# A change to a kernel

A Trainium2 kernel in raw Bass. Each change is traced through the code before it is run; then its result is given, and at the end why.

## The inputs

The reference program's inputs, by name, type and shape:

~~~text
x: float32 [2, 2048, 512]
ctx_1024: float32 [2, 154, 512]
itok_BxS2_4_31999: int32 [2, 154]
ctxb_2048x64: float32 [2, 154, 64]
mask_BxS2_ik0: int32 [2, 154]
L0_xattn_A: float32 [64, 64]
L0_xattn_Bmat: float32 [512, 64]
L0_xattn_Cmat: float32 [64, 512]
L0_xattn_W_in: float32 [512, 512]
L0_xattn_b_in: float32 [512]
L0_xattn_W_qkv: float32 [1536, 512]
L0_xattn_b_qkv: float32 [1536]
L0_xattn_W_o: float32 [512, 512]
L0_xattn_b_o: float32 [512]
L0_xattn_W_prog: float32 [512, 64]
L0_xattn_b_prog: float32 [512]
L0_xattn_g1: float32 [512]
L0_xattn_beta1: float32 [512]
L0_xattn_g2: float32 [512]
L0_xattn_beta2: float32 [512]
L1_xattn_Wq: float32 [512, 1024]
L1_xattn_bq: float32 [1024]
L1_xattn_Wk: float32 [512, 1024]
L1_xattn_bk: float32 [1024]
L1_xattn_Wv: float32 [512, 1024]
L1_xattn_bv: float32 [1024]
L1_xattn_Wo: float32 [1024, 512]
L1_xattn_bo: float32 [512]
L1_xattn_gamma: float32 [512]
L1_xattn_beta: float32 [512]
~~~

## The kernel

This version passes the check below. Parts that the changes do not touch are left out, as marked.

~~~python
from collections import Counter
from contextlib import ExitStack
import concourse.bass as bass
from concourse import mybir
F32 = mybir.dt.float32
F32R = mybir.dt.float32r
I32 = mybir.dt.int32
ALU = mybir.AluOpType
ACT = mybir.ActivationFunctionType
AX_X = mybir.AxisListType.X
P = 128
D = 512
KC = D // P
BATCH, SEQ = 2, 2048
TOKENS = BATCH * SEQ
BLOCK = 512
TILES = BLOCK // P
NBLK = TOKENS // BLOCK
BLK_PER_BATCH = SEQ // BLOCK
SLOTS = 2 * TILES
KEYS = 154
MAIN = P
REM = KEYS - MAIN
GAP = 32
CW = 2 * MAIN + 2 * GAP
HD = 64
PAIRW = 2 * KEYS
SECOND = MAIN + GAP
PW = SECOND + KEYS
STATE = 64
EPS = 1e-5
SCALE = 1.0 / 8.0
MASKED = 3.0e38
NO_KEY = 2.0e38
CHUNK = 16
CHUNKS = SEQ // CHUNK
ROUNDS = 2
SETTLED = 2.0 ** -18
def load_row(row):
    return row.rearrange("(a n) -> a n", a=1).broadcast_to([P, row.shape[0]])
PREV, CUR, NEXT = -1, 0, 1
def layer0_items(first=False, last=False):
    out = []
    a = lambda *x: out.append(x)
    steps = TILES * KC
    q_at = {8: 0, 10: 1, 12: 2, 14: 3}
    for g in range(steps):
        t, u = divmod(g, KC)
        tail = (CUR, t - 1) if t else (PREV, TILES - 1)
        has_tail = t > 0 or not first
        if g == 0 and not last:
            for j in range(TILES - 1):
                a("LD", NEXT, j)
        if g + 1 < steps:
            a("S", CUR, g + 1)
        elif not last:
            a("S", NEXT, 0)
        if not last:
            if g < TILES - 1:
                a("LN", NEXT, g)
            if g == 5:
                a("LN", NEXT, TILES - 1)
            if g == 2:
                a("XT", NEXT, 1)
            if g == 6:
                a("XT", NEXT, 3)
            if g in q_at:
                a("Q", NEXT, q_at[g])
        if has_tail and u == 1:
            a("WO", *tail)
        if has_tail and u == 3:
            a("YT", *tail)
        a("PT", CUR, g)
        if has_tail and u == 0:
            a("OT", *tail)
        if not last:
            if g == 1:
                a("XT", NEXT, 0)
            if g == 3:
                a("XT", NEXT, 2)
        a("PV", CUR, g)
        if u == 3:
            a("ON", CUR, t)
        if has_tail and u == 3:
            a("U", *tail)
            a("ST", *tail)
        if g == 3 and not last:
            a("LD", NEXT, TILES - 1)
    return out
def layer0_start():
    out = [("LD", NEXT, j) for j in range(TILES)]
    for j in range(TILES):
        out += [("LN", NEXT, j), ("XT", NEXT, j)]
    return out + [("Q", NEXT, c) for c in range(KC)] + [("S", NEXT, 0)]
def layer0_end():
    return [(k, CUR, TILES - 1) for k in ("OT", "WO", "YT", "U", "ST")]
def layer1_items(first=False, last=False):
    out = []
    a = lambda *x: out.append(x)
    pairs = 2 * KC
    steps = TILES * pairs
    ss_at, xt_at = {2: 0, 3: 1, 6: 2, 10: 3}, {4: 0, 7: 1, 8: 2, 11: 3}
    q_at = {g: c for c, g in enumerate((12, 14, 15, 18, 20, 22, 26, 28))}
    for g in range(steps):
        t, u = divmod(g, pairs)
        tail = (CUR, t - 1) if t else (PREV, TILES - 1)
        has_tail = t > 0 or not first
        if g == 0 and not last:
            for j in range(TILES - 1):
                a("LD", NEXT, j)
        if g + 1 < steps:
            a("S", CUR, g + 1)
        elif not last:
            a("S", NEXT, 0)
        if not last:
            if g in ss_at:
                a("SS", NEXT, ss_at[g])
            if g in xt_at:
                a("XT", NEXT, xt_at[g])
            if g in q_at:
                a("Q", NEXT, q_at[g])
        if u == 5:
            a("WO", CUR, 2 * t)
        if has_tail and u == 1:
            a("WO", tail[0], 2 * tail[1] + 1)
        a("PT", CUR, g)
        if u == 4:
            a("OT", CUR, 2 * t)
        if has_tail and u == 0:
            a("OT", tail[0], 2 * tail[1] + 1)
        a("PV", CUR, g)
        if u % KC == 3:
            a("ON", CUR, g // KC)
        if has_tail and u == 5:
            a("ST", *tail)
        if g == 5 and not last:
            a("LD", NEXT, TILES - 1)
    return out
def layer1_start():
    out = [("LD", NEXT, j) for j in range(TILES)]
    for j in range(TILES):
        out += [("SS", NEXT, j), ("XT", NEXT, j)]
    return out + [("Q", NEXT, c) for c in range(2 * KC)] + [("S", NEXT, 0)]
def layer1_end():
    return [("OT", CUR, 2 * TILES - 1), ("WO", CUR, 2 * TILES - 1), ("ST", CUR, TILES - 1)]
ALSO = {"SS": ("T",), "XT": ("T", "split"), "OT": ("T", "split"), "YT": ("T", "split"),
        "Q": ("G",), "U": ("G", "cat_read"), "WO": ("cat_read",)}
def counted(items, par):
    n = Counter()
    for kind, rel, idx in items:
        n[kind] += 1
        n.update(ALSO.get(kind, ()))
        if kind in ("LD", "ST"):
            n[kind, TILES * ((par + rel) % 2) + idx] += 1
    return n
class Item:
    def __init__(self, kind, blk, par, idx, seen, per=None, trip=0):
        self.kind, self.blk, self.par, self.idx = kind, blk, par, idx
        self.seen, self.per, self.trip = Counter(seen), per or {}, trip
    def done(self, x):
        return self.seen[x] + (self.per[x] * self.trip if self.per.get(x) else 0)
    def side(self, x):
        assert self.per.get(x, 0) % 2 == 0
        return self.seen[x] % 2
    @property
    def batch(self):
        return self.blk // BLK_PER_BATCH
    @property
    def tile(self):
        return self.blk * TILES + self.idx
    @property
    def slot(self):
        return TILES * self.par + self.idx
def walk(eng, start, items, end):
    base = Counter()
    def straight(some, n, par):
        for kind, rel, idx in some:
            yield Item(kind, n + rel, (par + rel) % 2, idx, base)
            base.update(counted([(kind, rel, idx)], par))
    yield from straight(start, -1, 1)
    yield from straight(items(first=True), 0, 0)
    body = items()
    trips = (NBLK - 2) // 2
    per = counted(body, 1) + counted(body, 0)
    with eng.Fori(0, trips, 1) as i:
        seen = Counter(base)
        for half in range(2):
            n, par = 2 * i + (1 + half), (1 + half) % 2
            for kind, rel, idx in body:
                yield Item(kind, n + rel, (par + rel) % 2, idx, seen, per, i)
                seen.update(counted([(kind, rel, idx)], par))
    for x in per:
        base[x] += per[x] * trips
    yield from straight(items(last=True), NBLK - 1, (NBLK - 1) % 2)
    yield from straight(end, NBLK - 1, (NBLK - 1) % 2)
def after(eng, sem, value):
    if isinstance(value, int) and value <= 0:
        return
    eng.wait_ge(sem, value)
class Chain:
    def __init__(self, eng, sem):
        self.eng, self.sem, self.n = eng, sem, 0
    def then(self, ins):
        self.n += 1
        ins.then_inc(self.sem, 1)
        self.eng.wait_ge(self.sem, self.n)
def product(nc, out, stationary, moving, start, stop):
    (sh, sl), (mh, ml) = stationary, moving
    nc.tensor.matmul(out, sh, mh, start=start, stop=False)
    nc.tensor.matmul(out, sh, ml, start=False, stop=False)
    return nc.tensor.matmul(out, sl, mh, start=False, stop=stop)
def build(nc, a, y_dram):
    scratch = nc.dram_tensor("x1_dram", (TOKENS, D), F32, kind="Internal").ap()
    with ExitStack() as ctx:
        sb, sem = makers(nc, ctx)
        keep = dict(
# ... lines 217 to 220 left out
            bank=[ctx.enter_context(nc.psum_tensor(f"bank{i}", [P, 512], F32)) for i in range(8)],
# ... lines 222 to 246 left out
def makers(nc, ctx):
    sb = lambda name, shape, dt: ctx.enter_context(nc.sbuf_tensor(name, shape, dt))
    sem = lambda name: ctx.enter_context(nc.semaphore(name))
    return sb, sem
def attention_tensors(sb, tag, pairs):
    width = pairs * P
    return dict(
        pairs=pairs,
# ... lines 255 to 262 left out
def evacuate_keys(nc, bank, l, u, bias):
    for e, (main, rem) in enumerate(((0, MAIN), (KEYS + REM, KEYS))):
        rows = slice(HD * e, HD * e + HD)
        nc.scalar.activation(l["kbd"][rows, :, u, main:main + MAIN],
                             bank[rows, 0:2 * MAIN].rearrange("p (b k) -> p b k", b=BATCH),
                             ACT.Identity, bias=bias[rows])
        last = nc.scalar.activation(l["kbd"][rows, :, u, rem:rem + REM],
                                    bank[rows, 2 * MAIN:CW].rearrange("p (b k) -> p b k", b=BATCH)[:, :, 0:REM],
                                    ACT.Identity, bias=bias[rows])
    return last
def evacuate_values(nc, bank, l, group, col):
    if group < BATCH:
        return nc.scalar.activation(l["vm"][:, group, col:col + D], bank[:], ACT.Copy)
    first = col // P
    for b in range(BATCH):
        for e in range(2):
            src = bank[GAP * b:GAP * b + REM, :].rearrange("p (u e d) -> p u e d", e=2, d=HD)[:, :, e, :]
            last = nc.scalar.activation(l["vr"][GAP * e:GAP * e + REM, b, first:first + D // P,
                                                HD * e:HD * e + HD], src, ACT.Copy)
    return last
def context_columns(group):
    return slice(group * MAIN, group * MAIN + (MAIN if group < BATCH else 2 * GAP))
def context_transposes(nc, bank, src, group, ident):
    w = MAIN if group < BATCH else 2 * GAP
    for k in range(KC):
        last = nc.tensor.transpose(bank[:, w * k:w * k + w], src[0:w, group, P * k:P * k + P], ident[0:w, 0:w])
    return last
def split_weight(nc, dve, l_pair, src, done):
    high, low = l_pair
    nc.vector.tensor_copy(high, src).then_inc(done[0], 1)
    done[1] += 1
    dve.wait_ge(done[0], done[1])
    nc.vector.tensor_tensor(low, src, high.bitcast(F32), ALU.subtract).then_inc(done[0], 1)
    done[1] += 1
def prepare_layer0(nc, ctx, sem, a, keep, l0):
    sb, _ = makers(nc, ctx)
    bank, ident = keep["bank"], keep["ident"]
    NQKV = 3 * KC
# ... lines 301 to 311 left out
    stats, mv = sb("ctx_stats", [P, 3, 6], F32), sb("ctx_mv", [P, 3, 2], F32)
    half, rstd = sb("ctx_minus_half", [P, 3], F32), sb("ctx_rstd", [P, 3], F32)
# ... lines 314 to 335 left out
    SMALL = 16 * 14
    block = ctx.enter_context(nc.Block())
    @block.sync
    def _(sp):
        sp.wait_ge(padded, 1)
        for b in range(BATCH):
            sp.dma_start(cx[:, b, :], a["ctx"][b, 0:MAIN, :]).then_inc(ctx_in, 16)
            sp.dma_start(cx[GAP * b:GAP * b + REM, 2, :], a["ctx"][b, MAIN:KEYS, :]).then_inc(ctx_in, 16)
        sp.dma_start(g1[:], load_row(a["g1"])).then_inc(row_in, 16)
        sp.dma_start(b1[:], load_row(a["beta1"])).then_inc(row_in, 16)
        wqkv = a["W_qkv"].rearrange("(m r p) n -> m p r n", p=P, r=KC)
        for m in (1, 2, 0):
            sp.dma_start(nat[:, KC * m:KC * m + KC, :], wqkv[m]).then_inc(w_in[m], 16)
        sp.dma_start(nat[:, NQKV:, :], a["W_o"].rearrange("(r p) n -> p r n", p=P)).then_inc(w_in[3], 16)
# ... lines 350 to 366 left out
        for n, (kind, i) in enumerate(jobs):
# ... lines 368 to 399 left out
    def _(pool):
        nc.gpsimd.memset(cx[0:2 * GAP, 2, :], 0.0).then_inc(padded, 1)
        nc.gpsimd.memset(bm[:], 0.0).then_inc(padded, 1)
        nc.gpsimd.memset(ppr[:], 0.0).then_inc(padded, 1)
        nc.gpsimd.memset(ident[:], 0.0).then_inc(pool_step, 1)
        nc.gpsimd.memset(half[:], -0.5).then_inc(pool_step, 1)
        pool.wait_ge(pool_step, 2)
        nc.gpsimd.affine_select(out=ident[:], in_=ident[:], compare_op=ALU.not_equal, fill=1.0, base=0,
                                pattern=[[-1, P]], channel_multiplier=1).then_inc(consts, 1)
        nc.gpsimd.memset(ones[:], 1.0).then_inc(consts, 1)
        nc.gpsimd.memset(l0["kbd"][:], 0.0).then_inc(zeroed, 1)
        nc.gpsimd.memset(l0["vr"][:], 0.0).then_inc(zeroed, 1)
        pool.wait_ge(ctx_stats, 1)
        nc.gpsimd.tensor_tensor(rstd[:], mv[:, :, 1], half[:], ALU.pow).then_inc(pool_step, 1)
        pool.wait_ge(pool_step, 3)
        for g in range(3):
            w = MAIN if g < BATCH else 2 * GAP
            nc.gpsimd.tensor_scalar(cxn[0:w, g, :], cx[0:w, g, :], mv[0:w, g, 0:1], rstd[0:w, g:g + 1],
                                    ALU.subtract, ALU.mult).then_inc(ctx_normed, 1)
        pool.wait_ge(ctx_normed, 3)
        nc.gpsimd.memset(keep["hu"][0:STATE, :, :], 0.0).then_inc(pool_step, 1)
        pool.wait_ge(pool_step, 4)
        nc.gpsimd.memset(keep["hu"][STATE:P, :, 0:1], 0.0)
    @block.vector
    def _(dve):
        step = Chain(dve, dve_step)
        step.then(nc.vector.memset(mv[:], 1.0))
        dve.wait_ge(ctx_in, 64)
        for g in range(3):
            w = MAIN if g < BATCH else 2 * GAP
            step.then(nc.vector.bn_stats(stats[0:w, g, :], cx[0:w, g, :]))
            step.then(nc.vector.bn_aggr(mv[0:w, g, :], stats[0:w, g, :]))
        nc.vector.tensor_scalar(mv[:, :, 1], mv[:, :, 1], EPS, None, ALU.add).then_inc(ctx_stats, 1)
        dve.wait_ge(row_in, 32)
        for r in rows_order:
            dve.wait_ge(w_in[r // KC], 16)
            step.then(nc.vector.tensor_tensor_reduce(out=product_out[:], in0=nat[:, r, :], in1=b1[:], scale=1.0,
                                                     scalar=0.0, op0=ALU.mult, op1=ALU.add,
                                                     accum_out=wb[:, r:r + 1]))
            nc.vector.tensor_tensor(nat[:, r, :], nat[:, r, :], g1[:], ALU.mult).then_inc(scaled, 1)
            if r == NQKV - 1:
                dve.wait_ge(small_in, SMALL)
                nc.vector.tensor_tensor(wbias[:, KC:], bqkv[:, KC:], wb[:, KC:], ALU.add).then_inc(biases, 1)
        step.then(nc.vector.tensor_tensor(wbias[:, 0:KC], bqkv[:, 0:KC], wb[:, 0:KC], ALU.add))
        nc.vector.tensor_scalar(l0["nbq"][:], wbias[:, 0:KC], -SCALE, None, ALU.mult)
        dve.wait_ge(consts, 2)
        dve.wait_ge(biases, 1)
        for k in range(KC):
            nc.vector.tensor_scalar(vb_wide[:, k, :], ones[:], wbias[:, 2 * KC + k:2 * KC + k + 1], None,
                                    ALU.mult).then_inc(vb_ready, 1)
        done = [split, 0]
        dve.wait_ge(drained, after_job["wT", KC - 1])
        split_weight(nc, dve, [w[:] for w in l0["wq"]], wt[:, 0], done)
        dve.wait_ge(drained, after_job["wT", NQKV + KC - 1])
        split_weight(nc, dve, [w[:] for w in l0["wo"]], wt[:, 3], done)
        dve.wait_ge(drained, after_job["mean", 0])
        for b in range(BATCH):
            nc.vector.tensor_scalar(mean_wide[:, b, :], ones[0:64, :], mean[:, b:b + 1], None,
                                    ALU.mult).then_inc(mean_ready, 1)
        dve.wait_ge(drained, after_job["wu", 0])
        for c in range(KC):
            ins = nc.vector.tensor_scalar(wug[:, c, :], wur[:, c, :], g2[:, c:c + 1], None, ALU.mult)
            step.then(ins)
        split_weight(nc, dve, [w[:] for w in l0["wu"]], wug[:], done)
        for b in range(BATCH):
            dve.wait_ge(drained, after_job["mod", b])
            nc.vector.tensor_tensor(l0["mod"][:, b, :], l0["mod"][:, b, :], bp[:], ALU.add)
        dve.wait_ge(drained, after_job["bo", 0])
        nc.vector.tensor_tensor(l0["bo"][:], l0["bo"][:], vbo[:], ALU.add)
# ... lines 469 to 471 left out
        for n, (kind, i) in enumerate(jobs):
# ... lines 473 to 526 left out
def scan_and_prepare_layer1(nc, ctx, sem, a, keep, l1):
    sb, _ = makers(nc, ctx)
    bank, ident, hu, aa = keep["bank"], keep["ident"], keep["hu"], keep["aa"]
    U = l1["pairs"]
    W = U * P
# ... lines 532 to 549 left out
    SMALL = 16 * (4 + 7)
    SCAN_STEPS = ROUNDS * CHUNK
    before = hu[:, :, 0:SEQ].rearrange("p b (c s) -> p b c s", s=CHUNK)
# ... lines 553 to 555 left out
    def _(sp):
        sp.dma_start(stq[:], a["Wq"].rearrange("(k p) n -> p k n", p=P)).then_inc(wq_in, 16)
        sp.dma_start(sto[:], a["Wo"].rearrange("(k p) n -> p k n", p=P)).then_inc(wo_in, 16)
        sp.wait_ge(padded, 1)
        for b in range(BATCH):
            sp.dma_start(cx[:, b, :], a["ctx"][b, 0:MAIN, :]).then_inc(small_in, 16)
            sp.dma_start(cx[GAP * b:GAP * b + REM, 2, :], a["ctx"][b, MAIN:KEYS, :]).then_inc(small_in, 16)
        sp.dma_start(stk[:], a["Wk"].rearrange("(k p) n -> p k n", p=P)).then_inc(wk_in, 16)
        for b in range(BATCH):
            sp.dma_start(mask_in[:, b, :], load_row(a["mask"][b])).then_inc(small_in, 16)
        sp.dma_start(bk[:], a["bk"].rearrange("(c p) -> p c", p=P), allow_slow_non_contiguous=True).then_inc(small_in, 16)
        sp.dma_start(bv[:], a["bv"].rearrange("(c p) -> p c", p=P), allow_slow_non_contiguous=True).then_inc(small_in, 16)
        sp.dma_start(l1["nbq"][:], a["bq"].rearrange("(c p) -> p c", p=P), allow_slow_non_contiguous=True).then_inc(small_in, 16)
        sp.dma_start(l1["bo"][:], load_row(a["bo"])).then_inc(small_in, 16)
        sp.dma_start(l1["gamma"][:], load_row(a["gamma"])).then_inc(small_in, 16)
        sp.wait_ge(split, 2)
        sp.dma_start(stq[:], a["Wv"].rearrange("(k p) n -> p k n", p=P)).then_inc(wv_in, 16)
        sp.dma_start(l1["beta"][:], load_row(a["beta"])).then_inc(wv_in, 16)
        sp.wait_ge(wv_in, 32)
    @block.gpsimd
    def _(pool):
        nc.gpsimd.memset(cx[0:2 * GAP, 2, :], 0.0).then_inc(padded, 1)
        nc.gpsimd.memset(ones[:], 1.0).then_inc(consts, 1)
        nc.gpsimd.memset(l1["kbd"][:], 0.0).then_inc(zeroed, 1)
        nc.gpsimd.memset(l1["vr"][:], 0.0).then_inc(zeroed, 1)
    @block.tensor
    def _(pe):
        def scan_step(t, s):
            for b in range(BATCH):
                pe.wait_ge(h_ready, BATCH * s + b + 1)
                nc.tensor.matmul(bank[b][0:STATE, 0:CHUNKS], aa[:], before[:, b, :, bass.ds(t, 1)],
                                 start=True, stop=True).then_inc(z_ready, 1)
# ... lines 588 to 591 left out
        pe.wait_ge(goods_ready, 1)
        nc.tensor.matmul(bank[2][0:1, 0:1], good[:], ones[0:STATE, 0:1], start=True, stop=True).then_inc(goods_summed, 1)
        pe.wait_ge(flag_ready, 1)
        unsettled = pe.value_load(flag[0:1, 0:1], min_val=0, max_val=1)
# ... lines 596 to 599 left out
        for n, (kind, i) in enumerate(jobs):
# ... lines 601 to 628 left out
    def _(act):
        def scan_step(t, s):
            for b in range(BATCH):
                act.wait_ge(z_ready, BATCH * s + b + 1)
                nc.scalar.activation(state[0:STATE, b, :, bass.ds(t, 1)], bank[b][0:STATE, 0:CHUNKS].unsqueeze(2),
                                     ACT.Silu).then_inc(h_ready, 1)
        act.sem_inc(h_ready, BATCH)
        for r in range(ROUNDS):
            with act.Fori(0, CHUNK - 1, 1) as t:
                scan_step(t, t + r * CHUNK)
            if r == ROUNDS - 1:
                act.wait_ge(ends_kept, 1)
            scan_step(CHUNK - 1, CHUNK - 1 + r * CHUNK)
        act.wait_ge(flag_ready, 1)
        unsettled = act.value_load(flag[0:1, 0:1], min_val=0, max_val=1)
        with act.If(unsettled > 0):
            with act.Fori(0, CHUNKS - ROUNDS, 1) as r:
                with act.Fori(0, CHUNK, 1) as t:
                    scan_step(t, r * CHUNK + t + SCAN_STEPS)
        for n, (kind, i) in enumerate(jobs):
            act.wait_ge(filled, n + 1)
            x = bank[n % 8]
            if kind == "ctxT":
                cols = context_columns(i)
                w = cols.stop - cols.start
                last = nc.scalar.activation(ct[:, :, cols], x[:, 0:KC * w].rearrange("p (k c) -> p k c", k=KC), ACT.Copy)
            elif kind == "keys":
                if i == 0:
                    act.wait_ge(small_in, SMALL)
                    act.wait_ge(zeroed, 2)
                last = evacuate_keys(nc, x, l1, i, bk[:, i:i + 1])
            elif kind == "values":
                last = evacuate_values(nc, x, l1, i[0], D * i[1])
            elif kind == "bo":
                last = nc.scalar.activation(vbo[:], x[:], ACT.Copy)
            last.then_inc(drained, 1)
    @block.vector
    def _(dve):
        step = Chain(dve, dve_step)
        done = [split, 0]
        dve.wait_ge(wq_in, 16)
        split_weight(nc, dve, [w[:] for w in l1["wq"]], stq[:], done)
        dve.wait_ge(h_ready, BATCH + BATCH * (ROUNDS - 1) * CHUNK)
        nc.vector.tensor_copy(ends[:], state[0:STATE, :, :, CHUNK - 1]).then_inc(ends_kept, 1)
        dve.wait_ge(wo_in, 16)
        split_weight(nc, dve, [w[:] for w in l1["wo"]], sto[:], done)
        dve.wait_ge(small_in, SMALL)
        step.then(nc.vector.tensor_scalar(l1["nbq"][:], l1["nbq"][:], -SCALE, None, ALU.mult))
        for h, (dst, src, n) in enumerate(((0, 0, KEYS), (REM, 0, MAIN), (0, MAIN, REM))):
            nc.vector.tensor_scalar(l1["mask"][:, :, min(h, 1), dst:dst + n], mask_in[:, :, src:src + n], 0, MASKED,
                                    ALU.is_equal, ALU.mult)
        dve.wait_ge(h_ready, BATCH + BATCH * SCAN_STEPS)
        dve.wait_ge(ends_kept, 1)
        now = state[0:STATE, :, :, CHUNK - 1]
        step.then(nc.vector.tensor_tensor(diff[:], now, ends[:], ALU.subtract))
        step.then(nc.vector.tensor_tensor(diff[:], diff[:], diff[:], ALU.mult))
        step.then(nc.vector.tensor_tensor(ends[:], now, now, ALU.mult))
        step.then(nc.vector.tensor_reduce(limit[:], ends[:].rearrange("p b c -> p (b c)"), AX_X, ALU.max))
        step.then(nc.vector.tensor_scalar(limit[:], limit[:], SETTLED * SETTLED, None, ALU.mult))
        step.then(nc.vector.tensor_scalar(diff[:], diff[:], limit[:], None, ALU.is_le))
        nc.vector.tensor_reduce(good[:], diff[:].rearrange("p b c -> p (b c)"), AX_X, ALU.add).then_inc(goods_ready, 1)
        dve.wait_ge(goods_summed, 1)
        nc.vector.tensor_scalar(flag[:], bank[2][0:1, 0:1], float(STATE * BATCH * CHUNKS) - 0.5, None,
                                ALU.is_lt).then_inc(flag_ready, 1)
        dve.wait_ge(consts, 1)
        for k in range(U):
            after(dve, wide_used, k - 3)
            nc.vector.tensor_scalar(bv_wide[:, k % 4, :], ones[:], bv[:, k:k + 1], None, ALU.mult).then_inc(wide_ready, 1)
        dve.wait_ge(drained, after_job["bo", 0])
        nc.vector.tensor_tensor(l1["bo"][:], l1["bo"][:], vbo[:], ALU.add)
def run_layer(nc, ctx, sem, layer, keep, l, src_dram, dst_dram):
    sb, _ = makers(nc, ctx)
    name = lambda x: f"{x}_l{layer}"
    U = l["pairs"]
    hu, cc, ident = keep["hu"], keep["cc"], keep["ident"]
    ring = sb(name("ring"), [P, SLOTS, D], F32)
# ... lines 705 to 711 left out
    sums = sb(name("sums"), [P, 2, 2 * KC], F32)
    inv = sb(name("inv"), [P, 2 * KC], F32)
    half = sb(name("minus_half"), [P, 1], F32)
    rstd = sb(name("rstd"), [P, 2], F32)
    stats, mv = sb(name("stats"), [P, 2, 6], F32), sb(name("mv"), [P, 2, 2], F32)
    if layer == 0:
        xn = sb(name("xn"), [P, 2, D], F32)
        yn = sb(name("yn"), [P, D], F32)
# ... lines 720 to 722 left out
    S, PT, O, T, G, W = keep["bank"][0:2], keep["bank"][2], keep["bank"][3], keep["bank"][4], keep["bank"][5:7], keep["bank"][7]
# ... lines 724 to 728 left out
        "probs_ready", "pt_filled", "pt_drained", "pv_done", "inverses", "heads_ready", "cat_used",
        "W_drained", "out_step", "out_stats", "out_rstd", "out_normed", "out_pool", "out_ready", "mask_ready",
        "passed_dve", "passed_pool")}
    plan = dict(
        start=layer0_start() if layer == 0 else layer1_start(),
        items=layer0_items if layer == 0 else layer1_items,
        end=layer0_end() if layer == 0 else layer1_end(),
    )
    rows = lambda it: bass.ds(it.tile * P, P)
    hu_flat = hu[:].rearrange("p b s -> p (b s)")
    hu_cols = lambda it: bass.ds(it.tile * P + it.batch + 1, P)
# ... lines 740 to 742 left out
    block = ctx.enter_context(nc.Block())
    @block.sync
    def _(sp):
        for it in walk(sp, **plan):
            if it.kind == "LD":
                stored = it.done(("ST", it.slot))
                if not isinstance(stored, int) or stored:
                    sp.wait_ge(slot_out[it.slot], 16 * stored)
                sp.dma_start(ring[:, it.slot, :], src_dram[rows(it), :]).then_inc(slot_in[it.slot], 16)
            elif it.kind == "ST":
                sp.wait_ge(s["out_ready"], it.done("ST") + 1)
                sp.dma_start(dst_dram[rows(it), :], ring[:, it.slot, :]).then_inc(slot_out[it.slot], 16)
        for i in range(SLOTS):
            sp.wait_ge(slot_out[i], 16 * (NBLK // 2))
    @block.tensor
    def _(pe):
        def transposes(it, chunk):
            after(pe, s["T_drained"], it.done("T"))
            for k in range(KC):
                last = nc.tensor.transpose(T[:, P * k:P * k + P], chunk(k), ident[:])
            last.then_inc(s["T_filled"], 1)
        for it in walk(pe, **plan):
            if it.kind == "SS":
                pe.wait_ge(s["hs_ready"], it.done("SS") + 1)
                after(pe, s["T_drained"], it.done("T"))
                nc.tensor.matmul(T[:], hs[:, it.side("SS"), :], cc[:], start=True, stop=True).then_inc(s["T_filled"], 1)
            elif it.kind == "XT":
                if layer == 0:
                    pe.wait_ge(s["tile_normed"], it.done("XT") + 1)
                    transposes(it, lambda k: xn[:, it.idx % 2, P * k:P * k + P])
                else:
# ... lines 774 to 780 left out
                last.then_inc(s["G_filled"], 1)
            elif it.kind == "S":
                t, u = divmod(it.idx, U)
                if it.idx == 0:
                    pe.wait_ge(s["G_drained"], it.done("G"))
                after(pe, s["probs_ready"], it.done("S") - 1)
                nc.tensor.matmul(S[it.idx % 2][:, 0:PAIRW], qt[it.par][:, u, P * t:P * t + P],
                                 kbd[:, bass.ds(it.batch * (U * PAIRW) + u * PAIRW, PAIRW)],
                                 start=True, stop=True).then_inc(s["scores_ready"], 1)
            elif it.kind == "PT":
                pe.wait_ge(s["probs_ready"], it.done("PT") + 1)
                after(pe, s["pt_drained"], it.done("PT"))
                side = it.idx % 2
# ... lines 794 to 796 left out
            elif it.kind == "PV":
                u, side = it.idx % U, it.idx % 2
                first, col = it.idx % KC == 0, P * (it.idx % KC)
                pe.wait_ge(s["pt_drained"], it.done("PT"))
                if first:
                    after(pe, s["heads_ready"], it.done("ON"))
                nc.tensor.matmul(O[:, col:col + P], pt[:, side, 2 * P:3 * P],
# ... lines 804 to 809 left out
            elif it.kind == "OT":
                pe.wait_ge(s["heads_ready"], it.done("ON"))
                transposes(it, lambda k: heads[:, P * k:P * k + P])
            elif it.kind == "WO":
# ... lines 814 to 816 left out
                    tile = it.done("WO") if layer == 0 else it.blk * TILES + it.idx // 2
                    after(pe, s["W_drained"], tile)
                for k in range(KC):
                    last = product(nc, W[:], [x[:, k, :] for x in cat], [w[:, KC * part + k, :] for w in l["wo"]],
                                   start=(k == 0 and part == 0), stop=(k == KC - 1 and (part == 1 or layer == 0)))
                last.then_inc(s["cat_used"], 1)
            elif it.kind == "YT":
                pe.wait_ge(s["out_normed"], it.done("YT") + 1)
                transposes(it, lambda k: yn[:, P * k:P * k + P])
            elif it.kind == "U":
                pe.wait_ge(s["T_drained"], it.done("T"))
                after(pe, s["G_drained"], it.done("G") - 1)
                for k in range(KC):
                    last = product(nc, G[it.side("G")][:, 0:P], [w[:, k, :] for w in l["wu"]],
                                   [x[:, k, :] for x in cat], start=(k == 0), stop=(k == KC - 1))
                last.then_inc(s["cat_used"], 1)
    @block.scalar
    def _(act):
        bank_T = T[:].rearrange("p (k c) -> p k c", k=KC)
        act.wait_ge(s["pads"], 1)
        for it in walk(act, **plan):
            if it.kind in ("XT", "OT", "YT"):
                act.wait_ge(s["T_filled"], it.done("T") + 1)
                if it.kind == "XT":
                    after(act, s["G_filled"], it.done("Q"))
                    dst = xt[0][:, :, P * it.idx:P * it.idx + P]
                else:
                    after(act, s["cat_used"], it.done("cat_read"))
                    dst = cat[0][:]
                nc.scalar.activation(dst, bank_T, ACT.Copy).then_inc(s["T_high"], 1)
            elif it.kind == "Q":
                act.wait_ge(s["G_filled"], it.done("Q") + 1)
                nc.scalar.activation(qt[it.par][:, it.idx, :], G[it.side("G")][:], ACT.Identity, scale=-SCALE,
                                     bias=l["nbq"][:, it.idx:it.idx + 1]).then_inc(s["G_drained"], 1)
            elif it.kind == "U":
                act.wait_ge(s["cat_used"], it.done("cat_read") + 1)
                nc.scalar.activation(hu_flat[STATE:P, hu_cols(it)], G[it.side("G")][STATE:P, 0:P], ACT.Identity,
                                     bias=l["ubias"][STATE:P]).then_inc(s["G_drained"], 1)
            elif it.kind == "S":
                side, o = it.idx % 2, it.idx // KC
                act.wait_ge(s["least_ready"], it.done("S") + 1)
                after(act, s["pt_filled"], it.done("S") - 1)
                for h in range(2):
                    col = 2 * (it.idx % KC) + h
                    last = nc.scalar.activation(probs[:, side, SECOND * h:SECOND * h + KEYS], S[side][:, KEYS * h:KEYS * h + KEYS],
                                                ACT.Exp, scale=-1.0, bias=least[:, it.idx % 4, h:h + 1],
                                                accum_out=sums[:, o % 2, col:col + 1])
                last.then_inc(s["probs_ready"], 1)
    @block.vector
    def _(dve):
        bank_T = T[:].rearrange("p (k c) -> p k c", k=KC)
        def statistics(which, x, step, count, ready):
            nc.vector.bn_stats(stats[:, which, :], x).then_inc(step, 1)
            dve.wait_ge(step, 2 * count + 1)
            dve.sem_inc(s["passed_dve"], 1)
            nc.vector.bn_aggr(mv[:, which, :], stats[:, which, :]).then_inc(step, 1)
            dve.wait_ge(step, 2 * count + 2)
            nc.vector.tensor_scalar(mv[:, which, 1:2], mv[:, which, 1:2], EPS, None, ALU.add).then_inc(ready, 1)
        for it in walk(dve, **plan):
            if it.kind == "LN":
                dve.wait_ge(slot_in[it.slot], 16 * it.done(("LD", it.slot)))
                after(dve, s["tile_normed"], it.done("LN"))
                statistics(0, ring[:, it.slot, :], s["tile_step"], it.done("LN"), s["tile_stats"])
            elif it.kind == "SS":
                dve.wait_ge(slot_in[it.slot], 16 * it.done(("LD", it.slot)))
                dve.wait_ge(s["T_filled"], it.done("T") + 1)
                nc.vector.tensor_tensor(ring[:, it.slot, :], T[:], ring[:, it.slot, :], ALU.add).then_inc(s["T_drained"], 1)
            elif it.kind in ("XT", "OT", "YT"):
                dve.wait_ge(s["T_high"], it.done("split") + 1)
                high, low = ([x[:, :, P * it.idx:P * it.idx + P] for x in xt] if it.kind == "XT" else [x[:] for x in cat])
                nc.vector.tensor_tensor(low, bank_T, high.bitcast(F32), ALU.subtract).then_inc(s["T_drained"], 1)
            elif it.kind == "S":
                if layer == 1 and it.idx == 0:
                    after(dve, s["least_ready"], it.done("S"))
                    nc.vector.tensor_copy(mask[:].rearrange("p h k -> p (h k)"), l["mask"][:].rearrange("p b h k -> p (b h k)")[
                        :, bass.ds(it.batch * PAIRW, PAIRW)]).then_inc(s["mask_ready"], 1)
                    dve.wait_ge(s["mask_ready"], it.blk + 1)
                dve.wait_ge(s["scores_ready"], it.done("S") + 1)
                after(dve, s["probs_ready"], it.done("S") - 3)
# ... lines 896 to 906 left out
            elif it.kind == "PT":
                dve.wait_ge(s["pt_filled"], it.done("PT") + 1)
                after(dve, s["pv_done"], it.done("PT") - 1)
                nc.vector.tensor_copy(pt[:, it.idx % 2, :], PT[:, 0:3 * P]).then_inc(s["pt_drained"], 1)
            elif it.kind == "ON":
                dve.wait_ge(s["pv_done"], KC * (it.done("ON") + 1))
                nc.vector.reciprocal(inv[:], sums[:, it.idx % 2, :]).then_inc(s["inverses"], 1)
                dve.wait_ge(s["inverses"], it.done("ON") + 1)
                nc.vector.tensor_tensor(heads[:].rearrange("p (h d) -> p h d", d=HD), O[:].rearrange("p (h d) -> p h d", d=HD),
                                        inv[:].unsqueeze(2).to_broadcast([P, 2 * KC, HD]), ALU.mult).then_inc(s["heads_ready"], 1)
            elif it.kind == "WO" and (layer == 0 or it.idx % 2 == 1):
                tile = it.blk * TILES + (it.idx if layer == 0 else it.idx // 2)
                slot = TILES * it.par + (it.idx if layer == 0 else it.idx // 2)
                x = ring[:, slot, :]
                dve.wait_ge(s["cat_used"], it.done("cat_read") + 1)
                dve.wait_ge(s["bias_added"], tile + 1)
                nc.vector.tensor_tensor(x, W[:], x, ALU.add).then_inc(s["W_drained"], 1)
                dve.wait_ge(s["W_drained"], tile + 1)
                after(dve, s["out_normed"], tile)
                statistics(1, x, s["out_step"], tile, s["out_stats"])
    @block.gpsimd
    def _(pool):
        nc.gpsimd.memset(probs[:], 0.0)
        nc.gpsimd.memset(half[:], -0.5).then_inc(s["pads"], 1)
        pool.wait_ge(s["pads"], 1)
        for it in walk(pool, **plan):
            if it.kind == "LN":
                x = ring[:, it.slot, :]
                pool.wait_ge(s["tile_stats"], it.done("LN") + 1)
                nc.gpsimd.tensor_tensor(rstd[:, 0:1], mv[:, 0, 1:2], half[:], ALU.pow).then_inc(s["tile_rstd"], 1)
                pool.wait_ge(s["tile_rstd"], it.done("LN") + 1)
                after(pool, s["T_filled"], it.done("T"))
                pool.sem_inc(s["passed_pool"], 1)
                nc.gpsimd.tensor_scalar(xn[:, it.idx % 2, :], x, mv[:, 0, 0:1], rstd[:, 0:1], ALU.subtract,
                                        ALU.mult).then_inc(s["tile_normed"], 1)
                pool.wait_ge(s["tile_normed"], it.done("LN") + 1)
                nc.gpsimd.tensor_tensor(x, x, l["bo"][:], ALU.add).then_inc(s["bias_added"], 1)
            elif it.kind == "SS":
                after(pool, s["T_filled"], it.done("T"))
                nc.gpsimd.tensor_copy(hs[:, it.side("SS"), :], hu_flat[:, hu_cols(it)]).then_inc(s["hs_ready"], 1)
            elif it.kind == "XT" and layer == 1:
                x = ring[:, it.slot, :]
                pool.wait_ge(s["T_filled"], it.done("T") + 1)
                nc.gpsimd.tensor_tensor(x, x, l["bo"][:], ALU.add).then_inc(s["bias_added"], 1)
            elif it.kind == "WO" and (layer == 0 or it.idx % 2 == 1):
                tile = it.blk * TILES + (it.idx if layer == 0 else it.idx // 2)
                x = ring[:, TILES * it.par + (it.idx if layer == 0 else it.idx // 2), :]
                pool.wait_ge(s["out_stats"], tile + 1)
                nc.gpsimd.tensor_tensor(rstd[:, 1:2], mv[:, 1, 1:2], half[:], ALU.pow).then_inc(s["out_rstd"], 1)
                pool.wait_ge(s["out_rstd"], tile + 1)
                if layer == 0:
                    after(pool, s["T_filled"], it.done("T"))
                pool.sem_inc(s["passed_pool"], 1)
                nc.gpsimd.tensor_scalar(yn[:] if layer == 0 else x, x, mv[:, 1, 0:1], rstd[:, 1:2], ALU.subtract,
                                        ALU.mult).then_inc(s["out_normed"], 1)
                pool.wait_ge(s["out_normed"], tile + 1)
                if layer == 0:
                    pool.sem_inc(s["passed_pool"], 1)
                    nc.gpsimd.tensor_tensor(x, x, l["mod"][:].rearrange("p b n -> p (b n)")[:, bass.ds(it.batch * D, D)],
                                            ALU.add).then_inc(s["out_ready"], 1)
                else:
                    nc.gpsimd.tensor_tensor(x, x, l["gamma"][:], ALU.mult).then_inc(s["out_pool"], 1)
                    pool.wait_ge(s["out_pool"], tile + 1)
                    nc.gpsimd.tensor_tensor(x, x, l["beta"][:], ALU.add).then_inc(s["out_ready"], 1)
_INS = {
    "x": "x", "ctx": "ctx_1024", "pp": "ctxb_2048x64", "mask": "mask_BxS2_ik0",
# ... lines 973 to 979 left out
def kernel(**inputs):
# ... lines 981 to 986 left out
    for short, name in _INS.items():
# ... lines 988 to 991 left out
        args[short] = nc.dram_tensor(f"in_{short}_dram", x.shape, _mybir.dt.from_np(x.dtype), kind="ExternalInput").ap()
    y = nc.dram_tensor("y_dram", (TOKENS, D), _mybir.dt.float32, kind="ExternalOutput").ap()
# ... lines 994 to 997 left out
~~~

## The check

Each version is built for the chip and then run in the instruction-level simulator with its race detector on. The run must end, and the outputs must be finite and agree with the reference within bounds. A version can fail by a data race, a semaphore race, a deadlock, NaN or inf, wrong values, a read of memory that it has not written, or a refusal by the build. The simulator fills memory that was never written with NaN and refuses most reads of bytes that still belong to an earlier tile.

## Change 1, to the kernel above

~~~diff
--- before.py
+++ after.py
@@ -39,110 +39,50 @@
 def load_row(row):
     return row.rearrange("(a n) -> a n", a=1).broadcast_to([P, row.shape[0]])
 PREV, CUR, NEXT = -1, 0, 1
-def layer0_items(first=False, last=False):
-    out = []
-    a = lambda *x: out.append(x)
+AHEAD, FILL, TURN, VALUES, DRAIN, REFILL, STORE = range(7)
+def layer0_places():
     steps = TILES * KC
-    q_at = {8: 0, 10: 1, 12: 2, 14: 3}
-    for g in range(steps):
-        t, u = divmod(g, KC)
-        tail = (CUR, t - 1) if t else (PREV, TILES - 1)
-        has_tail = t > 0 or not first
-        if g == 0 and not last:
-            for j in range(TILES - 1):
-                a("LD", NEXT, j)
-        if g + 1 < steps:
-            a("S", CUR, g + 1)
-        elif not last:
-            a("S", NEXT, 0)
-        if not last:
-            if g < TILES - 1:
-                a("LN", NEXT, g)
-            if g == 5:
-                a("LN", NEXT, TILES - 1)
-            if g == 2:
-                a("XT", NEXT, 1)
-            if g == 6:
-                a("XT", NEXT, 3)
-            if g in q_at:
-                a("Q", NEXT, q_at[g])
-        if has_tail and u == 1:
-            a("WO", *tail)
-        if has_tail and u == 3:
-            a("YT", *tail)
-        a("PT", CUR, g)
-        if has_tail and u == 0:
-            a("OT", *tail)
-        if not last:
-            if g == 1:
-                a("XT", NEXT, 0)
-            if g == 3:
-                a("XT", NEXT, 2)
-        a("PV", CUR, g)
-        if u == 3:
-            a("ON", CUR, t)
-        if has_tail and u == 3:
-            a("U", *tail)
-            a("ST", *tail)
-        if g == 3 and not last:
-            a("LD", NEXT, TILES - 1)
-    return out
-def layer0_start():
-    out = [("LD", NEXT, j) for j in range(TILES)]
-    for j in range(TILES):
-        out += [("LN", NEXT, j), ("XT", NEXT, j)]
-    return out + [("Q", NEXT, c) for c in range(KC)] + [("S", NEXT, 0)]
-def layer0_end():
-    return [(k, CUR, TILES - 1) for k in ("OT", "WO", "YT", "U", "ST")]
-def layer1_items(first=False, last=False):
-    out = []
-    a = lambda *x: out.append(x)
+    put = [(g - 1, AHEAD, "S", g) for g in range(steps)] + [(g, TURN, "PT", g) for g in range(steps)]
+    put += [(g + 1, VALUES, "PV", g) for g in range(steps)]
+    for t in range(TILES):
+        end = KC * (t + 1)
+        put += [(end, DRAIN, "ON", t), (end + 1, REFILL, "OT", t), (end + 2, REFILL, "WO", t), (end + 3, DRAIN, "RD", t),
+                (end + 4, REFILL, "YT", t), (end + 5, DRAIN, "U", t), (end + 4, STORE, "ST", t)]
+    for j, (load, norm, turn) in enumerate(((0, 0, 1), (0, 1, 3), (0, 3, 5), (4, 6, 8))):
+        put += [(load - steps, STORE, "LD", j), (norm - steps, STORE, "LN", j), (turn - steps, FILL, "XT", j)]
+    put += [(g, FILL, "Q", c) for c, g in enumerate((9 - steps, 12 - steps, 15 - steps, 0))]
+    return steps, put
+def layer1_places():
     pairs = 2 * KC
     steps = TILES * pairs
-    ss_at, xt_at = {2: 0, 3: 1, 6: 2, 10: 3}, {4: 0, 7: 1, 8: 2, 11: 3}
-    q_at = {g: c for c, g in enumerate((12, 14, 15, 18, 20, 22, 26, 28))}
-    for g in range(steps):
-        t, u = divmod(g, pairs)
-        tail = (CUR, t - 1) if t else (PREV, TILES - 1)
-        has_tail = t > 0 or not first
-        if g == 0 and not last:
-            for j in range(TILES - 1):
-                a("LD", NEXT, j)
-        if g + 1 < steps:
-            a("S", CUR, g + 1)
-        elif not last:
-            a("S", NEXT, 0)
-        if not last:
-            if g in ss_at:
-                a("SS", NEXT, ss_at[g])
-            if g in xt_at:
-                a("XT", NEXT, xt_at[g])
-            if g in q_at:
-                a("Q", NEXT, q_at[g])
-        if u == 5:
-            a("WO", CUR, 2 * t)
-        if has_tail and u == 1:
-            a("WO", tail[0], 2 * tail[1] + 1)
-        a("PT", CUR, g)
-        if u == 4:
-            a("OT", CUR, 2 * t)
-        if has_tail and u == 0:
-            a("OT", tail[0], 2 * tail[1] + 1)
-        a("PV", CUR, g)
-        if u % KC == 3:
-            a("ON", CUR, g // KC)
-        if has_tail and u == 5:
-            a("ST", *tail)
-        if g == 5 and not last:
-            a("LD", NEXT, TILES - 1)
-    return out
-def layer1_start():
-    out = [("LD", NEXT, j) for j in range(TILES)]
-    for j in range(TILES):
-        out += [("SS", NEXT, j), ("XT", NEXT, j)]
-    return out + [("Q", NEXT, c) for c in range(2 * KC)] + [("S", NEXT, 0)]
-def layer1_end():
-    return [("OT", CUR, 2 * TILES - 1), ("WO", CUR, 2 * TILES - 1), ("ST", CUR, TILES - 1)]
+    put = [(g - 1, AHEAD, "S", g) for g in range(steps)] + [(g, TURN, "PT", g) for g in range(steps)]
+    put += [(g + 1, VALUES, "PV", g) for g in range(steps)]
+    for o in range(2 * TILES):
+        end = KC * (o + 1)
+        put += [(end, DRAIN, "ON", o), (end + 1, REFILL, "OT", o), (end + 2, REFILL, "WO", o)]
+        if o % 2:
+            put += [(end + 3, DRAIN, "RD", o // 2), (end + 6, STORE, "ST", o // 2)]
+    for j, (load, add, turn) in enumerate(((0, 5, 6), (0, 6, 7), (0, 7, 8), (6, 9, 10))):
+        put += [(load - steps, STORE, "LD", j), (add - steps, FILL, "SS", j), (turn - steps, FILL, "XT", j)]
+    put += [(g, FILL, "Q", c) for c, g in enumerate((12 - steps, 16 - steps, 20 - steps, 24 - steps, 28 - steps, 0, 2, 4))]
+    return steps, put
+class Plan:
+    def __init__(self, steps, put):
+        self.steps, self.put = steps, sorted(put, key=lambda x: (x[0], x[1]))
+    def start(self):
+        return [(kind, NEXT, idx) for step, _, kind, idx in self.put if step < 0]
+    def items(self, first=False, last=False):
+        at = []
+        for rel in (PREV, CUR, NEXT):
+            if (rel == PREV and first) or (rel == NEXT and last):
+                continue
+            for step, phase, kind, idx in self.put:
+                here = step + rel * self.steps
+                if 0 <= here < self.steps:
+                    at.append((here, phase, kind, rel, idx))
+        return [(kind, rel, idx) for _, _, kind, rel, idx in sorted(at, key=lambda x: (x[0], x[1]))]
+    def end(self):
+        return [(kind, CUR, idx) for step, _, kind, idx in self.put if step >= self.steps]
 ALSO = {"SS": ("T",), "XT": ("T", "split"), "OT": ("T", "split"), "YT": ("T", "split"),
         "Q": ("G",), "U": ("G", "cat_read"), "WO": ("cat_read",)}
 def counted(items, par):
@@ -171,15 +111,15 @@
     @property
     def slot(self):
         return TILES * self.par + self.idx
-def walk(eng, start, items, end):
+def walk(eng, plan):
     base = Counter()
     def straight(some, n, par):
         for kind, rel, idx in some:
             yield Item(kind, n + rel, (par + rel) % 2, idx, base)
             base.update(counted([(kind, rel, idx)], par))
-    yield from straight(start, -1, 1)
-    yield from straight(items(first=True), 0, 0)
-    body = items()
+    yield from straight(plan.start(), -1, 1)
+    yield from straight(plan.items(first=True), 0, 0)
+    body = plan.items()
     trips = (NBLK - 2) // 2
     per = counted(body, 1) + counted(body, 0)
     with eng.Fori(0, trips, 1) as i:
@@ -191,8 +131,8 @@
                 seen.update(counted([(kind, rel, idx)], par))
     for x in per:
         base[x] += per[x] * trips
-    yield from straight(items(last=True), NBLK - 1, (NBLK - 1) % 2)
-    yield from straight(end, NBLK - 1, (NBLK - 1) % 2)
+    yield from straight(plan.items(last=True), NBLK - 1, (NBLK - 1) % 2)
+    yield from straight(plan.end(), NBLK - 1, (NBLK - 1) % 2)
 def after(eng, sem, value):
     if isinstance(value, int) and value <= 0:
         return
@@ -712,7 +652,7 @@
     sums = sb(name("sums"), [P, 2, 2 * KC], F32)
     inv = sb(name("inv"), [P, 2 * KC], F32)
     half = sb(name("minus_half"), [P, 1], F32)
-    rstd = sb(name("rstd"), [P, 2], F32)
+    rstd = sb(name("rstd"), [P, 2, 2], F32)
     stats, mv = sb(name("stats"), [P, 2, 6], F32), sb(name("mv"), [P, 2, 2], F32)
     if layer == 0:
         xn = sb(name("xn"), [P, 2, D], F32)
@@ -729,11 +669,7 @@
         "probs_ready", "pt_filled", "pt_drained", "pv_done", "inverses", "heads_ready", "cat_used",
         "W_drained", "out_step", "out_stats", "out_rstd", "out_normed", "out_pool", "out_ready", "mask_ready",
         "passed_dve", "passed_pool")}
-    plan = dict(
-        start=layer0_start() if layer == 0 else layer1_start(),
-        items=layer0_items if layer == 0 else layer1_items,
-        end=layer0_end() if layer == 0 else layer1_end(),
-    )
+    plan = Plan(*(layer0_places() if layer == 0 else layer1_places()))
     rows = lambda it: bass.ds(it.tile * P, P)
     hu_flat = hu[:].rearrange("p b s -> p (b s)")
     hu_cols = lambda it: bass.ds(it.tile * P + it.batch + 1, P)
@@ -743,7 +679,7 @@
     block = ctx.enter_context(nc.Block())
     @block.sync
     def _(sp):
-        for it in walk(sp, **plan):
+        for it in walk(sp, plan):
             if it.kind == "LD":
                 stored = it.done(("ST", it.slot))
                 if not isinstance(stored, int) or stored:
@@ -761,7 +697,7 @@
             for k in range(KC):
                 last = nc.tensor.transpose(T[:, P * k:P * k + P], chunk(k), ident[:])
             last.then_inc(s["T_filled"], 1)
-        for it in walk(pe, **plan):
+        for it in walk(pe, plan):
             if it.kind == "SS":
                 pe.wait_ge(s["hs_ready"], it.done("SS") + 1)
                 after(pe, s["T_drained"], it.done("T"))
@@ -781,7 +717,7 @@
                 last.then_inc(s["G_filled"], 1)
             elif it.kind == "S":
                 t, u = divmod(it.idx, U)
-                if it.idx == 0:
+                if it.idx < U:
                     pe.wait_ge(s["G_drained"], it.done("G"))
                 after(pe, s["probs_ready"], it.done("S") - 1)
                 nc.tensor.matmul(S[it.idx % 2][:, 0:PAIRW], qt[it.par][:, u, P * t:P * t + P],
@@ -797,7 +733,7 @@
             elif it.kind == "PV":
                 u, side = it.idx % U, it.idx % 2
                 first, col = it.idx % KC == 0, P * (it.idx % KC)
-                pe.wait_ge(s["pt_drained"], it.done("PT"))
+                pe.wait_ge(s["pt_drained"], it.done("PV") + 1)
                 if first:
                     after(pe, s["heads_ready"], it.done("ON"))
                 nc.tensor.matmul(O[:, col:col + P], pt[:, side, 2 * P:3 * P],
@@ -834,7 +770,7 @@
     def _(act):
         bank_T = T[:].rearrange("p (k c) -> p k c", k=KC)
         act.wait_ge(s["pads"], 1)
-        for it in walk(act, **plan):
+        for it in walk(act, plan):
             if it.kind in ("XT", "OT", "YT"):
                 act.wait_ge(s["T_filled"], it.done("T") + 1)
                 if it.kind == "XT":
@@ -871,8 +807,9 @@
             dve.sem_inc(s["passed_dve"], 1)
             nc.vector.bn_aggr(mv[:, which, :], stats[:, which, :]).then_inc(step, 1)
             dve.wait_ge(step, 2 * count + 2)
+            nc.vector.tensor_scalar(mv[:, which, 0:1], mv[:, which, 0:1], -1.0, None, ALU.mult)
             nc.vector.tensor_scalar(mv[:, which, 1:2], mv[:, which, 1:2], EPS, None, ALU.add).then_inc(ready, 1)
-        for it in walk(dve, **plan):
+        for it in walk(dve, plan):
             if it.kind == "LN":
                 dve.wait_ge(slot_in[it.slot], 16 * it.done(("LD", it.slot)))
                 after(dve, s["tile_normed"], it.done("LN"))
@@ -914,11 +851,9 @@
                 dve.wait_ge(s["inverses"], it.done("ON") + 1)
                 nc.vector.tensor_tensor(heads[:].rearrange("p (h d) -> p h d", d=HD), O[:].rearrange("p (h d) -> p h d", d=HD),
                                         inv[:].unsqueeze(2).to_broadcast([P, 2 * KC, HD]), ALU.mult).then_inc(s["heads_ready"], 1)
-            elif it.kind == "WO" and (layer == 0 or it.idx % 2 == 1):
-                tile = it.blk * TILES + (it.idx if layer == 0 else it.idx // 2)
-                slot = TILES * it.par + (it.idx if layer == 0 else it.idx // 2)
-                x = ring[:, slot, :]
-                dve.wait_ge(s["cat_used"], it.done("cat_read") + 1)
+            elif it.kind == "RD":
+                tile, x = it.done("RD"), ring[:, it.slot, :]
+                dve.wait_ge(s["cat_used"], it.done("cat_read"))
                 dve.wait_ge(s["bias_added"], tile + 1)
                 nc.vector.tensor_tensor(x, W[:], x, ALU.add).then_inc(s["W_drained"], 1)
                 dve.wait_ge(s["W_drained"], tile + 1)
@@ -929,16 +864,20 @@
         nc.gpsimd.memset(probs[:], 0.0)
         nc.gpsimd.memset(half[:], -0.5).then_inc(s["pads"], 1)
         pool.wait_ge(s["pads"], 1)
-        for it in walk(pool, **plan):
+        def normalised(which, out, x, step, count, done):
+            nc.gpsimd.tensor_tensor(rstd[:, which, 0:1], mv[:, which, 1:2], half[:], ALU.pow).then_inc(step, 1)
+            pool.wait_ge(step, 2 * count + 1)
+            nc.gpsimd.tensor_tensor(rstd[:, which, 1:2], mv[:, which, 0:1], rstd[:, which, 0:1], ALU.mult).then_inc(step, 1)
+            pool.wait_ge(step, 2 * count + 2)
+            if layer == 0:
+                after(pool, s["T_filled"], it.done("T"))
+            pool.sem_inc(s["passed_pool"], 1)
+            nc.gpsimd.tensor_scalar(out, x, rstd[:, which, 0:1], rstd[:, which, 1:2], ALU.mult, ALU.add).then_inc(done, 1)
+        for it in walk(pool, plan):
             if it.kind == "LN":
                 x = ring[:, it.slot, :]
                 pool.wait_ge(s["tile_stats"], it.done("LN") + 1)
-                nc.gpsimd.tensor_tensor(rstd[:, 0:1], mv[:, 0, 1:2], half[:], ALU.pow).then_inc(s["tile_rstd"], 1)
-                pool.wait_ge(s["tile_rstd"], it.done("LN") + 1)
-                after(pool, s["T_filled"], it.done("T"))
-                pool.sem_inc(s["passed_pool"], 1)
-                nc.gpsimd.tensor_scalar(xn[:, it.idx % 2, :], x, mv[:, 0, 0:1], rstd[:, 0:1], ALU.subtract,
-                                        ALU.mult).then_inc(s["tile_normed"], 1)
+                normalised(0, xn[:, it.idx % 2, :], x, s["tile_rstd"], it.done("LN"), s["tile_normed"])
                 pool.wait_ge(s["tile_normed"], it.done("LN") + 1)
                 nc.gpsimd.tensor_tensor(x, x, l["bo"][:], ALU.add).then_inc(s["bias_added"], 1)
             elif it.kind == "SS":
@@ -948,17 +887,10 @@
                 x = ring[:, it.slot, :]
                 pool.wait_ge(s["T_filled"], it.done("T") + 1)
                 nc.gpsimd.tensor_tensor(x, x, l["bo"][:], ALU.add).then_inc(s["bias_added"], 1)
-            elif it.kind == "WO" and (layer == 0 or it.idx % 2 == 1):
-                tile = it.blk * TILES + (it.idx if layer == 0 else it.idx // 2)
-                x = ring[:, TILES * it.par + (it.idx if layer == 0 else it.idx // 2), :]
+            elif it.kind == "RD":
+                tile, x = it.done("RD"), ring[:, it.slot, :]
                 pool.wait_ge(s["out_stats"], tile + 1)
-                nc.gpsimd.tensor_tensor(rstd[:, 1:2], mv[:, 1, 1:2], half[:], ALU.pow).then_inc(s["out_rstd"], 1)
-                pool.wait_ge(s["out_rstd"], tile + 1)
-                if layer == 0:
-                    after(pool, s["T_filled"], it.done("T"))
-                pool.sem_inc(s["passed_pool"], 1)
-                nc.gpsimd.tensor_scalar(yn[:] if layer == 0 else x, x, mv[:, 1, 0:1], rstd[:, 1:2], ALU.subtract,
-                                        ALU.mult).then_inc(s["out_normed"], 1)
+                normalised(1, yn[:] if layer == 0 else x, x, s["out_rstd"], tile, s["out_normed"])
                 pool.wait_ge(s["out_normed"], tile + 1)
                 if layer == 0:
                     pool.sem_inc(s["passed_pool"], 1)
~~~

### Trace

1. Hunks in order.
- `layer0_places`, `layer1_places` and `Plan` replace the hand-written item lists; they set the order of all kinds and add a kind `RD`.
- `walk` takes a `Plan`; its counters are unchanged.
- `rstd` grows to [P,2,2], 8 more bytes per partition.
- PE `S` waits on `G_drained` for `it.idx < U`, formerly only for idx 0.
- PE `PV` waits `pt_drained >= done("PV") + 1`.
- DVE `statistics` gains an in-place negation of `mv[:, which, 0:1]`.
- DVE and Pool output work moves from `WO` to `RD`, touching W, `ring`, `bias_added`, `W_drained`, `out_*`.
- Pool `normalised` does two steps on `rstd`, with `tile_rstd`/`out_rstd` rising by 2 per tile.

2. Range of places. Layer 0 has 16 steps; the smallest place is -16 (LD, LN 0), the largest 21 (`U` 3). Layer 1 has 32 steps, from -32 to 38 (`ST` 3). Each lies in PREV, CUR or NEXT, so `start()` takes negative places, `items` 0 to steps-1, and `end()` the rest. `first=True` drops only PREV and `last=True` only NEXT. Each item of block 0, a middle block and block 7 occurs once.

3. Q and S, layer 0. Q0..Q3 sit at -7, -4, -1, 0 and S g at g-1. S0 (AHEAD at -1) precedes Q2, but reads only u=0. S1 at 0 needs Q1, S2 at 1 needs Q2 (-1), S3 at 2 needs Q3 (0). `if it.idx < U: pe.wait_ge(s["G_drained"], it.done("G"))` covers each. Layer 1: Q5, Q6, Q7 at 0, 2, 4; S5, S6, S7 at 4, 5, 6. At step 4, AHEAD S5 needs Q5 from step 0. Every first read is covered; S 8 onward follows those waits on PE.

4. Could `xt` be overwritten before the late Qs read it? Layer 0 XT0 of NEXT is at step 1, after Q3 at 0; layer 1 XT0 is at 6, after Q7 at 4. ACT does `after(act, s["G_filled"], it.done("Q"))`, which now includes those Qs, and the DVE low half waits `T_high`. Q0 of layer 0 (-7) follows XT3 (-8). The Q waits on PE are in left-out lines. `qt[it.par]` alternates by block: Q0 NEXT is filled on PE after every S of the block that last used that side.

5. G parity. Q and U give 8 per block in layer 0, Q gives 8 in layer 1; per trip 16, even, so `side("G")` asserts nothing and all engines see one order. U waits `done("G") - 1`, leaving two banks.

6. PT/PV skew. At step g the order is S g+1, PT g, PV g-1. PV g has `done("PV") = g`, so it waits `pt_drained >= g+1`: exactly PT g. DVE PT g waits `pv_done >= done("PT") - 1 = g-1`, meaning PV g-2 is finished, so side g%2 is free. PE PT g waits `pt_drained >= g`, so the PT bank is free. ACT S g waits `pt_filled >= g-1`, so PT g-2 has read that `probs` side. All are earlier in the list.

7. ON. Layer 0 t=0: PV3 at step 4 VALUES, ON0 at 4 DRAIN, PV4 at 5. PV4 is `first` and waits `heads_ready >= done("ON") = 1`, so the O bank is read before it is overwritten. For t=3, PV15 and ON3 fall in step 0 as PREV; PV0 of CUR is at step 1, again after ON3. `heads` is read by OT at end+1; the next ON waits on `pv_done` from PVs issued after OT. The Trainium skill's TensorE page has matmuls completing in program order, and a transpose is a matmul.

8. `sums[:, o % 2]`: is the side reused before ON reads it? S of group o+2 begins at step 4o+7, ON o is at 4o+4. ACT waits `least_ready` for S, produced by DVE after it passed `dve.wait_ge(s["inverses"], ...)`. Across blocks, layer 0 S0 NEXT is at 15 and ON2 at 12; S4 is at 3, ON3 at 0. Closed.

9. `cat`, layer 0: OT t at 4t+5, WO at 4t+6, YT at 4t+8, U at 4t+9 DRAIN, OT t+1 at 4t+9 REFILL. U precedes the next OT by phase, and ACT waits `cat_used >= done("cat_read")`. U waits `T_drained >= done("T")`, which includes YT. WO's first waits are left out; its shown `W_drained` wait for tile t needs RD t-1 at 4t+3, earlier. Layer 1: WO 2t at 8t+6 follows RD t-1 at 8t+3.

10. RD. DVE waits `cat_used >= done("cat_read")` without +1. WO is now an earlier item, already counted; U t-1 (4t+5) comes before WO t (4t+6), so the count includes WO t exactly. `tile = it.done("RD")`: 0, 1, 2, 3 in block 0, then `seen + 8*i` in the loop, equal to blk*4+idx. `n[kind] += 1` counts RD. `it.slot` uses the tile index in both layers, as RD's idx is `o // 2` in layer 1. PREV shifts parity properly.

11. `yn` and `xn` reuse. YT t-1 at 4t+4 precedes RD t at 4t+7, and `after(pool, s["T_filled"], it.done("T"))` covers it. YT waits `out_normed >= done("YT")+1`, from RD at end+3. LN j reuses the side of XT j-2: LN2 -13 against XT0 -15, LN3 -10 against XT1 -13. LN0/LN1 of the next block follow XT2/XT3. The closure reads `it` from the enclosing loop after it is bound.

12. The negation has no increment; can Pool read the mean early? It follows `dve.wait_ge(step, 2 * count + 2)`, so bn_aggr has finished. The EPS instruction behind it carries `ready`; the VectorE queue is strict FIFO by the Trainium skill's TensorE page, and the next op waits for the pipeline to empty by its VectorE page. The two ops touch different columns. That second statement alone is no visibility fence, but here the reader is Pool behind a later instruction's completion increment. The passing kernel relies on the same shape where `memset(probs)` without an increment is covered by the `pads` increment of the next Pool op; that is Pool, so a small doubt remains over DVE.

13. Reuse of `mv` and `rstd`. The next bn_aggr waits `tile_normed >= done("LN")` or `out_normed >= tile`, after Pool's last use. Pool's pow is waited at 2c+1, the product at 2c+2, each increment from Pool itself, so no other increment can satisfy them. The following pow comes after a wait on `tile_normed` or `out_normed`. Scalars `rstd[:, which, 0:1]` and `1:2` are [P,1] fp32. x*r + (-mean*r) is the same value up to rounding.

14. Ring slots. Layer 0 ST2 PREV is at step 0 STORE and ST3 PREV at 4 STORE; LD2 and LD3 NEXT share those places, but PREV is appended first and the sort is stable. Hence `done(("ST", slot))` includes them. Layer 1: ST3 at 38, step 6, the place of LD3. The final wait 16*4 per slot matches four stores.

15. Layer 1 SS/XT: step 6 holds XT0 then SS1, step 7 XT1 then SS2. `transposes` waits `T_drained >= done("T")`, so the SS addition into `ring` is finished. The `bo` addition waits for `T_filled` of its own XT, after the read. Its DVE RD waits `bias_added >= tile+1`.

16. Deadlock. Each traced wait asks for an earlier item, or another engine's part of the same item in a fixed direction (DVE RD to Pool RD; PE to ACT to DVE on T). With one common order this has no cycle. SP's ST2 before LD0 waits on RD2 from step 15, which needs no later load.

17. Weighing. No fault was found. The riskiest new access is the un-incremented negation read by Pool, closed by `.then_inc(ready, 1)` on the next DVE instruction; next is the skewed `pt` read, closed by `done("PV") + 1`. The forecast is a pass, with residual risk in left-out waits of Q and WO.

Verdict before the run: it passes the check (chance of passing: 82 in 100).

### Result

The version passed the check.

## Why change 1 passed

A near version read memory that it had not written, or went out of bounds:

~~~text
RuntimeError: Attempt to read data for sbuf tensor probsT_l0 (id: 62) accessed memory that's potentially conflicting with
  - wt (line 188, 
~~~

From that version to this one:

~~~diff
--- before.py
+++ after.py
@@ -78,5 +78,5 @@
                 continue
             for step, phase, kind, idx in self.put:
-                here = step + rel * -self.steps
+                here = step + rel * self.steps
                 if 0 <= here < self.steps:
                     at.append((here, phase, kind, rel, idx))
~~~

The easiest thing to break is the folding of one placement table into three blocks. `here = step + rel * self.steps` puts the places past 15 of layer 0 (PV 15 and ON 3 at 16) into the next block's first steps as PREV. It puts the negative places into the block before as NEXT. `plan.items(first=True)` then drops exactly the tails that have no predecessor.

The near version had `rel * -self.steps`. PV 15 then gets `here` = 16 - 16 = 0 with `rel` NEXT, so block 0 keeps it. At step 0 the only PT is number 0, which fills `pt[:, 0, :]`. PV 15 has `done("PV")` = 0, so its wait `pt_drained >= 1` is met by that PT. With `side` = 15 % 2 = 1 it reads `pt[:, 1, ...]`, which nothing has written. The message's `probsT_l0` is likely `pt`, whose allocation is not printed, and `wt` is the earlier tensor on those bytes.

With the right sign, PV g stands one step after PT g. `pe.wait_ge(s["pt_drained"], it.done("PV") + 1)` then names PT g itself, and both use side g % 2. A count wait orders the read only while items keep their numbering. That rule comes from the code, and the refusal of unwritten bytes from the check and the message.

The trace in hindsight. The forecast was right. Step 2 decided it with step 6: each item occurs once, only PREV is dropped at the start, and the count in PV means its own PT. Step 2 stated the effect of the `here` formula without quoting it. Step 7 placed PV 15 and ON 3 at step 0 as PREV, which is the placement the near version lost. Step 12 leaves out that the same VectorE page lets a next op that is not held start before the pipeline empties.

The pass settles, for the simulator, the left-out waits that steps 4 and 9 leaned on. It also settles there the negation of `mv[:, which, 0:1]` without an increment (step 12). For the chip, step 12 rests on in-order VectorE completion and no run shows it. Step 17 ranked that negation first and did not name the block fold as a risk.

To carry over. When hand-written schedules become a table folded over neighbouring blocks, place the first and last entries by hand in block 0 and check the sign of the fold. Then check that each counted wait still names the item whose buffer side is read.
